# Reordering the last units of the first attention layer, with the queue conditions and the feed-forward plan that follow from the new order

A Trainium2 kernel in Tile, reviewed for correctness before it was run.

## The reference

~~~python
import numpy as np
import jax
import jax.numpy as jnp
def _softmax(x, axis=-1):
    return jax.nn.softmax(x, axis=axis)
def _gelu(x):
    return jax.nn.gelu(x, approximate=True)
def _silu(x):
    return jax.nn.silu(x)
def _sigmoid(x):
    return jax.nn.sigmoid(x)
def _layernorm(x, axis=-1, eps=1e-05):
    m = jnp.mean(x, axis=axis, keepdims=True)
    v = jnp.var(x, axis=axis, keepdims=True)
    return (x - m) / jnp.sqrt(v + eps)
def _scatter_add(tgt, idx, src, axis=0):
    return tgt.at[idx].add(src)
def _segment_sum(src, seg, n):
    return jax.ops.segment_sum(src, seg, n)
kernel_name = 'mk_seq_preln_d2_jaxref_r8_d6b3ec'
def setup_inputs(seed: int=0):
    np.random.seed(seed)
    _w = jnp.asarray
    def _L0_attn_setup():
        import jax, jax.numpy as jnp
        import numpy as np
        B, S, E, H, Dh = (2, 256, 128, 16, 64)
        key = jax.random.key(seed)
        ks = jax.random.split(key, 8)
        w = 0.02
        return {'x': jax.random.normal(ks[0], (B, S, E), jnp.float32), 'Wq': jax.random.normal(ks[1], (H, Dh, E), jnp.float32) * w, 'bq': jax.random.normal(ks[2], (H, Dh), jnp.float32) * w, 'Wk': jax.random.normal(ks[3], (H, Dh, E), jnp.float32) * w, 'bk': jax.random.normal(ks[4], (H, Dh), jnp.float32) * w, 'Wv': jax.random.normal(ks[5], (H, Dh, E), jnp.float32) * w, 'bv': jax.random.normal(ks[6], (H, Dh), jnp.float32) * w, 'proj': jax.random.normal(ks[7], (H * Dh, E), jnp.float32) * w}
    _L0_attn_in = _L0_attn_setup()
    def _L0_ffn_setup():
        import jax, jax.numpy as jnp
        import numpy as np
        B, C, D, O = (4, 512, 128, 128)
        PROJ = 32
        RANKS = [1, 2, 4, 8]
        E = len(RANKS)
        CLAMP_MAX = float(np.log(1.0 / 0.01))
        def _l2norm(v, axis):
            return v / jnp.maximum(jnp.linalg.norm(v, axis=axis, keepdims=True), 1e-12)
        key = jax.random.key(seed)
        ks = jax.random.split(key, 16)
        inp = {'x': jax.random.normal(ks[0], (B, C, D), dtype=jnp.float32), 'W': jax.random.normal(ks[1], (O, D), dtype=jnp.float32) / np.sqrt(D), 'Wp': jax.random.normal(ks[2], (PROJ, D), dtype=jnp.float32) / np.sqrt(D), 'bp': jnp.zeros((PROJ,), dtype=jnp.float32), 'sim': jax.random.normal(ks[3], (PROJ, E), dtype=jnp.float32) * 0.01, 'temp': jnp.full((1,), np.log(1.0 / 0.5), dtype=jnp.float32)}
        for i, r in enumerate(RANKS):
            inp[f'Wd{i}'] = jax.random.normal(ks[4 + 2 * i], (r, D), dtype=jnp.float32) / r
            inp[f'Wu{i}'] = jax.random.normal(ks[5 + 2 * i], (O, r), dtype=jnp.float32) * 0.01
        return inp
    _L0_ffn_in = _L0_ffn_setup()
    def _L1_attn_setup():
        import jax, jax.numpy as jnp
        import numpy as np
        NUM_HEADS = 16
        key = jax.random.key(seed)
        k1, k2, k3, k4 = jax.random.split(key, 4)
        d_model = 128
        B, S = (4, 256)
        scale = 1.0 / np.sqrt(d_model)
        x = jax.random.normal(k1, (B, S, d_model), dtype=jnp.float32)
        W_k = jax.random.normal(k2, (d_model, d_model), dtype=jnp.float32) * scale
        W_v = jax.random.normal(k3, (d_model, d_model), dtype=jnp.float32) * scale
        W_o = jax.random.normal(k4, (d_model, d_model), dtype=jnp.float32) * scale
        return {'x': x, 'W_k': W_k, 'W_v': W_v, 'W_o': W_o}
    _L1_attn_in = _L1_attn_setup()
    def _L1_ffn_setup():
        import jax, jax.numpy as jnp
        import numpy as np
        B, T, C = (2, 64, 128)
        I = 512
        E = 8
        K = 2
        key = jax.random.key(seed)
        ks = jax.random.split(key, 8)
        s = 0.02
        return {'x': jax.random.normal(ks[0], (B, T, C), jnp.float32), 'Wr1': jax.random.normal(ks[1], (C, C // 4), jnp.float32) * s, 'br1': jnp.zeros((C // 4,), jnp.float32), 'Wr2': jax.random.normal(ks[2], (C // 4, E), jnp.float32) * s, 'br2': jnp.zeros((E,), jnp.float32), 'Ws1': jax.random.normal(ks[3], (C, I), jnp.float32) * s, 'bs1': jnp.zeros((I,), jnp.float32), 'Ws2': jax.random.normal(ks[4], (I, C), jnp.float32) * s, 'bs2': jnp.zeros((C,), jnp.float32), 'We1': jax.random.normal(ks[5], (E, C, I), jnp.float32) * s, 'be1': jnp.zeros((E, I), jnp.float32), 'We2': jax.random.normal(ks[6], (E, I, C), jnp.float32) * s, 'be2': jnp.zeros((E, C), jnp.float32)}
    _L1_ffn_in = _L1_ffn_setup()
    _d = {'L0_attn_x': _L0_attn_in['x'], 'L0_attn_Wq': _L0_attn_in['Wq'], 'L0_attn_bq': _L0_attn_in['bq'], 'L0_attn_Wk': _L0_attn_in['Wk'], 'L0_attn_bk': _L0_attn_in['bk'], 'L0_attn_Wv': _L0_attn_in['Wv'], 'L0_attn_bv': _L0_attn_in['bv'], 'L0_attn_proj': _L0_attn_in['proj'], 'L0_ffn_W': _L0_ffn_in['W'], 'L0_ffn_Wp': _L0_ffn_in['Wp'], 'L0_ffn_bp': _L0_ffn_in['bp'], 'L0_ffn_sim': _L0_ffn_in['sim'], 'L0_ffn_temp': _L0_ffn_in['temp'], 'L0_ffn_Wd0': _L0_ffn_in['Wd0'], 'L0_ffn_Wu0': _L0_ffn_in['Wu0'], 'L0_ffn_Wd1': _L0_ffn_in['Wd1'], 'L0_ffn_Wu1': _L0_ffn_in['Wu1'], 'L0_ffn_Wd2': _L0_ffn_in['Wd2'], 'L0_ffn_Wu2': _L0_ffn_in['Wu2'], 'L0_ffn_Wd3': _L0_ffn_in['Wd3'], 'L0_ffn_Wu3': _L0_ffn_in['Wu3'], 'L1_attn_W_k': _L1_attn_in['W_k'], 'L1_attn_W_v': _L1_attn_in['W_v'], 'L1_attn_W_o': _L1_attn_in['W_o'], 'L1_ffn_Wr1': _L1_ffn_in['Wr1'], 'L1_ffn_br1': _L1_ffn_in['br1'], 'L1_ffn_Wr2': _L1_ffn_in['Wr2'], 'L1_ffn_br2': _L1_ffn_in['br2'], 'L1_ffn_Ws1': _L1_ffn_in['Ws1'], 'L1_ffn_bs1': _L1_ffn_in['bs1'], 'L1_ffn_Ws2': _L1_ffn_in['Ws2'], 'L1_ffn_bs2': _L1_ffn_in['bs2'], 'L1_ffn_We1': _L1_ffn_in['We1'], 'L1_ffn_be1': _L1_ffn_in['be1'], 'L1_ffn_We2': _L1_ffn_in['We2'], 'L1_ffn_be2': _L1_ffn_in['be2']}
    _x0 = _d['L0_attn_x']
    _d['L0_attn_x'] = jax.random.normal(jax.random.fold_in(jax.random.key(seed), 1), (2, 1024, 128), dtype=_x0.dtype)
    del _x0
    return _d
def reference(L0_attn_x, L0_attn_Wq, L0_attn_bq, L0_attn_Wk, L0_attn_bk, L0_attn_Wv, L0_attn_bv, L0_attn_proj, L0_ffn_W, L0_ffn_Wp, L0_ffn_bp, L0_ffn_sim, L0_ffn_temp, L0_ffn_Wd0, L0_ffn_Wu0, L0_ffn_Wd1, L0_ffn_Wu1, L0_ffn_Wd2, L0_ffn_Wu2, L0_ffn_Wd3, L0_ffn_Wu3, L1_attn_W_k, L1_attn_W_v, L1_attn_W_o, L1_ffn_Wr1, L1_ffn_br1, L1_ffn_Wr2, L1_ffn_br2, L1_ffn_Ws1, L1_ffn_bs1, L1_ffn_Ws2, L1_ffn_bs2, L1_ffn_We1, L1_ffn_be1, L1_ffn_We2, L1_ffn_be2):
    def _L0_attn_ref(x, Wq, bq, Wk, bk, Wv, bv, proj):
        import jax, jax.numpy as jnp
        import numpy as np
        B, S, E, H, Dh = (2, 256, 128, 16, 64)
        b, s, e = x.shape
        h, dh, _ = Wq.shape
        scale = jnp.sqrt(jnp.asarray(dh, x.dtype))
        q = jnp.einsum('bse,hde->bhsd', x, Wq) + bq[None, :, None, :]
        k = jnp.einsum('bse,hde->bhsd', x, Wk) + bk[None, :, None, :]
        v = jnp.einsum('bse,hde->bhsd', x, Wv) + bv[None, :, None, :]
        causal = jnp.triu(jnp.ones((s, s), bool), 1)
        scores = jnp.einsum('bhsd,bhtd->bhst', q, k) / scale
        scores = jnp.where(causal[None, None], -jnp.inf, scores)
        att = jax.nn.softmax(scores, axis=-1) / scale
        z = jnp.einsum('bhst,bhtd->bhsd', att, v)
        z = z.reshape(b, s, h * dh)
        return z @ proj
    def _L0_ffn_ref(x, W, Wp, bp, sim, temp, Wd0, Wu0, Wd1, Wu1, Wd2, Wu2, Wd3, Wu3):
        import jax, jax.numpy as jnp
        import numpy as np
        B, C, D, O = (4, 512, 128, 128)
        PROJ = 32
        RANKS = [1, 2, 4, 8]
        E = len(RANKS)
        CLAMP_MAX = float(np.log(1.0 / 0.01))
        def _l2norm(v, axis):
            return v / jnp.maximum(jnp.linalg.norm(v, axis=axis, keepdims=True), 1e-12)
        base = jnp.einsum('bcd,od->bco', x, W)
        xf = x.reshape(-1, x.shape[-1])
        proj = _l2norm(xf @ Wp.T + bp, axis=1)
        simn = _l2norm(sim, axis=0)
        scale = jnp.exp(jnp.minimum(temp, CLAMP_MAX))
        logits = proj @ simn * scale
        lw = jax.nn.softmax(logits, axis=1)
        top1 = jnp.argmax(lw, axis=1)
        ret = jnp.where(jnp.arange(E)[None, :] == top1[:, None], lw, 0.0)
        ret = ret.reshape(x.shape[0], x.shape[1], E)
        downs = (Wd0, Wd1, Wd2, Wd3)
        ups = (Wu0, Wu1, Wu2, Wu3)
        l = jnp.stack([jnp.einsum('bcr,or->bco', jnp.einsum('bcd,rd->bcr', x, d), u) for d, u in zip(downs, ups)], axis=2)
        res = jnp.sum(ret[..., None] * l, axis=2)
        return base + res
    def _L1_attn_ref(x, W_k, W_v, W_o):
        import jax, jax.numpy as jnp
        import numpy as np
        NUM_HEADS = 16
        B, S, D = x.shape
        H = NUM_HEADS
        dk = D // H
        inv_sqrt_dk = 1.0 / jnp.sqrt(jnp.asarray(dk, dtype=x.dtype))
        Q = (x @ W_k.T).reshape(B, S, H, dk).transpose(0, 2, 1, 3)
        sq_norm = jnp.sum(Q * Q, axis=-1, keepdims=True)
        dot = jnp.einsum('bhsk,bhtk->bhst', Q, Q)
        squared_dist = sq_norm - 2.0 * dot + sq_norm.transpose(0, 1, 3, 2)
        scores = -squared_dist * inv_sqrt_dk
        attn = jax.nn.softmax(scores, axis=-1)
        context_q = jnp.einsum('bhst,bhtk->bhsk', attn, Q)
        Wq_h = W_k.reshape(H, dk, D)
        Wv_h = W_v.reshape(H, dk, D)
        merged = jnp.einsum('hkd,hvd->hkv', Wq_h, Wv_h)
        attn_out = jnp.einsum('bhsk,hkv->bhsv', context_q, merged) * inv_sqrt_dk
        attn_out = attn_out.transpose(0, 2, 1, 3).reshape(B, S, D)
        return attn_out @ W_o.T
    def _L1_ffn_ref(x, Wr1, br1, Wr2, br2, Ws1, bs1, Ws2, bs2, We1, be1, We2, be2):
        import jax, jax.numpy as jnp
        import numpy as np
        B, T, C = (2, 64, 128)
        I = 512
        E = 8
        K = 2
        Bb, Tt, Cc = x.shape
        xf = x.reshape(-1, Cc)
        logits = jax.nn.relu(xf @ Wr1 + br1) @ Wr2 + br2
        gates = jax.nn.softmax(logits, axis=-1)
        tg, ti = jax.lax.top_k(gates, K)
        tg = jax.nn.softmax(tg / K, axis=-1)
        out = jax.nn.silu(xf @ Ws1 + bs1) @ Ws2 + bs2
        for e in range(E):
            h = jax.nn.silu(xf @ We1[e] + be1[e]) @ We2[e] + be2[e]
            w = jnp.sum(tg * (ti == e), axis=-1)
            out = out + w[:, None] * h
        return out.reshape(Bb, Tt, Cc)
    x = L0_attn_x
    x = x + _L0_attn_ref(_layernorm(x, axis=-1), L0_attn_Wq, L0_attn_bq, L0_attn_Wk, L0_attn_bk, L0_attn_Wv, L0_attn_bv, L0_attn_proj)
    x = x + _L0_ffn_ref(_layernorm(x, axis=-1), L0_ffn_W, L0_ffn_Wp, L0_ffn_bp, L0_ffn_sim, L0_ffn_temp, L0_ffn_Wd0, L0_ffn_Wu0, L0_ffn_Wd1, L0_ffn_Wu1, L0_ffn_Wd2, L0_ffn_Wu2, L0_ffn_Wd3, L0_ffn_Wu3)
    x = x + _L1_attn_ref(_layernorm(x, axis=-1), L1_attn_W_k, L1_attn_W_v, L1_attn_W_o)
    x = x + _L1_ffn_ref(_layernorm(x, axis=-1), L1_ffn_Wr1, L1_ffn_br1, L1_ffn_Wr2, L1_ffn_br2, L1_ffn_Ws1, L1_ffn_bs1, L1_ffn_Ws2, L1_ffn_bs2, L1_ffn_We1, L1_ffn_be1, L1_ffn_We2, L1_ffn_be2)
    return x
_drawn_inputs = setup_inputs
def setup_inputs(seed=0):
    import zlib
    import numpy as np
    out = dict(_drawn_inputs(seed))
    spreads = {'L0_ffn_bp': (0.0, 0.8),
     'L1_ffn_br1': (0.0, 0.437),
     'L1_ffn_br2': (0.0, 0.1),
     'L1_ffn_bs1': (0.0, 0.577),
     'L1_ffn_bs2': (0.0, 0.1),
     'L1_ffn_be1': (0.0, 0.745),
     'L1_ffn_be2': (0.0, 0.1)}
    factors = {'L0_attn_Wq': 8.0,
     'L0_attn_bq': 8.0,
     'L0_attn_Wk': 8.0,
     'L0_attn_bk': 64.0,
     'L0_attn_Wv': 8.0,
     'L0_attn_bv': 8.0,
     'L0_attn_proj': 8.0,
     'L0_ffn_Wp': 3.074,
     'L0_ffn_sim': 2.953,
     'L0_ffn_Wd0': 3.693,
     'L0_ffn_Wu0': 3.311,
     'L0_ffn_Wd1': 5.465,
     'L0_ffn_Wu1': 5.701,
     'L0_ffn_Wd2': 7.928,
     'L0_ffn_Wu2': 7.901,
     'L0_ffn_Wd3': 8.0,
     'L0_ffn_Wu3': 8.0,
     'L1_ffn_Wr1': 2.755}
    for name, (base, spread) in spreads.items():
        noise = np.random.default_rng([zlib.crc32(name.encode()), seed]).standard_normal(out[name].shape)
        drawn = base * np.exp(spread * noise) if base else spread * noise
        out[name] = jnp.asarray(drawn.astype(out[name].dtype))
    for name, factor in factors.items():
        out[name] = (out[name] * factor).astype(out[name].dtype)
    return out
~~~

## The kernel before

This version passed the check below.

Parts that the change does not touch are left out, as marked.

~~~python
import math
from contextlib import ExitStack, contextmanager
import concourse.bass as bass
import concourse.tile as tile
from concourse import mybir
from concourse.masks import make_identity
from concourse._compat import with_exitstack
FP = mybir.dt.float32
AF = mybir.ActivationFunctionType
ALU = mybir.AluOpType
AX = mybir.AxisListType
P = 128
EPS = 1e-5
NEG = -1e30
@with_exitstack
def two_layers(ctx: ExitStack, tc: tile.TileContext, a: dict, out: bass.AP):
    nc = tc.nc
    V, S, G, T = nc.vector, nc.scalar, nc.gpsimd, nc.tensor
    B, SEQ, D = a["L0_attn_x"].shape
    H, DH, _ = a["L0_attn_Wq"].shape
    NC = H * DH // P
    NB = SEQ // P
    NT = B * NB
    TOK = B * SEQ
    NG = TOK // 512
    ranks = [a[f"L0_ffn_Wd{i}"].shape[0] for i in range(4)]
    roff = [sum(ranks[:i]) for i in range(4)]
    NR = sum(ranks)
    NP = a["L0_ffn_Wp"].shape[0]
    H1, DK = 16, 8
    NE, _, I = a["L1_ffn_We1"].shape
    NF = I // P
    NH = a["L1_ffn_Wr1"].shape[1]
    const = ctx.enter_context(tc.tile_pool(name="const", bufs=1))
    xnp = ctx.enter_context(tc.tile_pool(name="xnp", bufs=2))
    work = ctx.enter_context(tc.tile_pool(name="work", bufs=3))
    small = ctx.enter_context(tc.tile_pool(name="small", bufs=4))
    banks = {}
    @contextmanager
    def dealt(waits="pool", **tags):
        assert sum(n * size for n, size in tags.values()) == 8
        with tc.tile_pool(name="ps", bufs=1, space=bass.MemoryType.PSUM, reuse_waits=waits) as pool:
            banks.update(pool=pool, tags=tags)
            yield
    def bank(tag):
        n, size = banks["tags"][tag]
        return banks["pool"].tile([P, size, 512], FP, tag=tag, name=f"{tag}p", bufs=n)
# ... lines 48 to 57 left out
    x = const.tile([P, NT, D], FP, name="x")
# ... lines 59 to 62 left out
    ident = const.tile([P, P], FP, name="ident")
    make_identity(nc, ident)
    NS = (2 * SEQ + NE * (P - 1)) // P
    dram = ctx.enter_context(tc.tile_pool(name="dram", bufs=1, space=bass.MemoryType.DRAM))
    rows = [dram.tile([SEQ, D], FP, name=f"rows{b}") for b in range(B)]
    given = [dram.tile([NS * P, D], FP, name=f"given{b}") for b in range(B)]
    def rsqrt_parts(y, v, least, op):
        c = small.tile(list(v.shape), FP, tag="rsq", name="rsq")
        def bound():
            V.tensor_scalar(c, v, least, None, op)
        def guess():
            S.activation(y, c, AF.Ln)
# ... lines 75 to 84 left out
    def layernorm_T():
        xnT = xnp.tile([P, TOK], FP, tag="xnT", name="xnT")
        for g in range(NG):
            mv = small.tile([P, 4, 2], FP, tag="mv", name="mv")
            for j in range(4):
                st = small.tile([P, V.BN_STATS_DIM], FP, tag="st", name="st")
                V.bn_stats(st, x[:, 4 * g + j, :])
                V.bn_aggr(mv[:, j, :], st)
            rstd = small.tile([P, 4], FP, tag="rstd", name="rstd")
            rsqrt(rstd, mv[:, :, 1], EPS, ALU.add)
            t = tr()
            for j in range(4):
                xn = work.tile([P, D], FP, tag="xn", name="xn")
# ... lines 98 to 109 left out
    wkT = const.tile([P, D], FP, name="wkT")
    m2 = const.tile([P, D], FP, name="m2")
    iota = const.tile([P, 1, NE], FP, name="iota")
    for e in range(NE):
        G.memset(iota[:, :, e : e + 1], float(NE - e))
    wr1 = const.tile([P, NH], FP, name="wr1")
    br1 = const.tile([NH, 1], FP, name="br1")
    wr2 = const.tile([NH, NE], FP, name="wr2")
    br2 = const.tile([P, 1, NE], FP, name="br2")
    be1 = const.tile([P, (NE + 1) * NF], FP, name="be1")
    be2 = const.tile([NE + 1, D], FP, name="be2")
    NQ = H1 // 4
    side_of = const.tile([P, 4], FP, name="side_of")
    pre = ExitStack()
    pp0 = pre.enter_context(tc.tile_pool(name="pre", bufs=1, side="right"))
    own = [pp0.tile([P, NB, H1, 32], FP, name="own0")]
    lT, rT = [[pp0.tile([P, SEQ], FP, name=f"{k}T0{g}") for g in range(2)] for k in "lr"]
# ... lines 127 to 131 left out
    def prepare(b, c, one, on, scratch):
        n = b * NB + 4 * c
        L = own[b][:, 4 * c : 4 * c + 4]
        w = {}
        def rows():
# ... lines 137 to 139 left out
            q3 = qp.rearrange("p j (h k) -> p (j h) k", k=DK)
            (S.copy if on is S else V.tensor_copy)(flat(L, slice(0, DK)), q3)
            w["sq"] = scratch()
            G.tensor_tensor(w["sq"], flat(L, slice(0, DK)), flat(L, slice(0, DK)), ALU.mult)
        def squares():
            nsq = small.tile([P, 4 * H1], FP, tag="nsq", name="nsq", bufs=1)
            V.tensor_reduce(nsq, w["sq"], AX.X, ALU.add, negate=True)
            V.tensor_copy(flat(L, slice(DK, DK + 2)), bcast(nsq, 2, [P, 4 * H1, 2]))
        def turn(g, one=one, on=on):
# ... lines 149 to 152 left out
            for k, dst in enumerate((lT[b][g], rT[b][g])):
                dst = dst[:, c * 512 : (c + 1) * 512]
                by, plus = side_of[:, 2 * k : 2 * k + 1], side_of[:, 2 * k + 1 : 2 * k + 2]
                if on is S:
                    S.activation(dst, t, AF.Identity, bias=plus, scale=by)
                else:
                    V.tensor_scalar(dst, t, by, plus, ALU.mult, ALU.add)
        return rows, squares, lambda *of: lambda: turn(*of)
    mid = ctx.enter_context(ExitStack())
    side = mid.enter_context(tc.tile_pool(name="side", bufs=1))
    W = NR + 4 + NP
    wall = side.tile([P, D + W], FP, name="wall")
    brow = side.tile([P, 1, W], FP, name="brow")
    wu = side.tile([P, 2, D], FP, name="wu")
    G.memset(wu, 0.0)
    downs = [side.tile([P, P], FP, name=f"down{i}") for i in range(2)]
# ... lines 169 to 171 left out
    with ExitStack() as l0:
        wp = l0.enter_context(tc.tile_pool(name="l0w", bufs=1))
        wqkvT = wp.tile([P, 3, H * DH], FP, name="wqkvT")
        RH = SEQ // H
        M2 = H // 2
        assert 2 * DH == P and 2 * RH == P and NC == NB and NB == 8
        proj = wp.tile([P, M2, D], FP, name="proj")
        bz = wp.tile([P, H], FP, name="bz")
        bqk = wp.tile([P, 2 * NC], FP, name="bqk")
        mask = wp.tile([P, SEQ], FP, name="mask")
# ... lines 182 to 188 left out
        qkv = l0.enter_context(tc.tile_pool(name="qkv", bufs=3))
        zp = l0.enter_context(tc.tile_pool(name="zp", bufs=3))
        early = l0.enter_context(ExitStack())
        early.enter_context(dealt(big=(2, 2), tr=(2, 1), acc=(2, 1)))
        stage = early.enter_context(tc.tile_pool(name="stage", bufs=1))
        nat = []
        for i, k in enumerate("qkv"):
            w = stage.tile([P, NC, D], FP, name=f"nat_{k}")
# ... lines 197 to 201 left out
        bnat = stage.tile([2 * NC, P], FP, name="bnat")
# ... lines 203 to 207 left out
        vnat = stage.tile([H, 2, DH], FP, name="vnat")
# ... lines 209 to 216 left out
        for k, src in names.items():
            raw[k] = stage.tile(list(src.shape), FP, name=f"raw_{k}")
            nc.gpsimd.dma_start(raw[k], src)
        raw["wd"] = stage.tile([NR, D], FP, name="raw_wd")
        raw["wu"] = stage.tile([P, P], FP, name="raw_wu")
# ... lines 222 to 229 left out
        simI = stage.tile([NP, 4 + NP], FP, name="simI")
        nc.gpsimd.dma_start(simI[:, :4], a["L0_ffn_sim"])
        bp = stage.tile([NP, 1], FP, name="bp")
        nc.gpsimd.dma_start(bp, a["L0_ffn_bp"].unsqueeze(1))
        temp = stage.tile([P, 1], FP, name="temp")
# ... lines 235 to 239 left out
        raw["be1"] = stage.tile([(NE + 1) * NF, P], FP, name="raw_be1")
# ... lines 241 to 245 left out
        xn2T = xnp.tile([P, TOK], FP, tag="xnT", name="xn2T")
# ... lines 247 to 253 left out
        def sides_of_rows():
            row = stage.tile([P, 4, 4, 32], FP, name="row")
# ... lines 256 to 264 left out
        def small_weights():
# ... lines 266 to 276 left out
            sq = stage.tile([NP, 4], FP, name="simsq")
            V.tensor_tensor(sq, sim, sim, ALU.mult)
            ones = stage.tile([NP, P], FP, name="ones")
# ... lines 280 to 282 left out
            colscale = stage.tile([P, 4], FP, name="colscale")
            rsqrt(colscale, t[:, 0, :4], 1e-24, ALU.max)
            V.tensor_scalar(temp, temp, float(math.log(1.0 / 0.01)), None, ALU.min)
            S.activation(temp, temp, AF.Exp)
            V.tensor_scalar(colscale, colscale, temp, None, ALU.mult)
            t = tr()
            mm(t[:, 0, :4], raw["wp"], sim)
            V.tensor_tensor(wall[:, sc : sc + 4], t[:, 0, :4], colscale, ALU.mult)
            V.tensor_copy(simI[:, 4:], ident[:NP, :NP])
            V.tensor_scalar(ones, ones, bp, None, ALU.mult)
            t = tr()
            mm(t[:, 0, : 4 + NP], ones, simI)
# ... lines 295 to 297 left out
            wvT = stage.tile([P, D], FP, name="wvT")
            woT = stage.tile([P, D], FP, name="woT")
            transposed(wvT, raw["wv"])
            transposed(woT, raw["wo"])
            bd = stage.tile([P, D], FP, name="bd")
            t = tr()
            mm(t[:, 0, :], wvT, wkT)
            V.tensor_scalar(bd, t[:, 0, :], 1.0 / math.sqrt(DK), None, ALU.mult)
            bd3 = bd.rearrange("p (h k) -> p h k", k=DK)
            G.affine_select(
# ... lines 308 to 317 left out
        SC = 1.0 / math.sqrt(DH)
        def project(unit):
            b, c = divmod(unit["n"], NC)
            q = unit["q"] = qkv.tile([P, NB, 2, DH], FP, tag="q", name="q")
            k = unit["k"] = qkv.tile([P, SEQ], FP, tag="k", name="k")
            v = unit["v"] = qkv.tile([P, NB, P], FP, tag="v", name="v", bufs=4)
# ... lines 324 to 337 left out
            def do_k(j, xs):
                t = heads(1, xs)
                V.tensor_scalar(k[:, bass.ts(j, 512)], t, bqk[:, NC + c : NC + c + 1], None, ALU.add)
            def do_v(j, xs):
                t = acc()
# ... lines 343 to 353 left out
        def scores(it):
            i, unit = it["i"], it["unit"]
            n = (i + 1) * P
            it["sc"] = [bank("sc").rearrange("p c q -> p (c q)")[:, :n] for hh in range(2)]
            for o in range(0, n, 512):
                w = min(512, n - o)
                for hh in range(2):
                    hs = slice(hh * DH, (hh + 1) * DH)
                    mm(
                        it["sc"][hh][:, o : o + w],
                        unit["q"][hs, i].rearrange("p r u -> p (r u)"), unit["k"][hs, o : o + w],
                    )
        def weigh(it):
            n = (it["i"] + 1) * P
            it["sum"] = small.tile([P, 2], FP, tag="sums", name="sums")
            it["p"] = []
            for hh in range(2):
                nmax = small.tile([P, 1], FP, tag="nmax", name="nmax")
                p = pp.tile([P, SEQ], FP, tag=f"p{hh}", name=f"p{hh}")
# ... lines 373 to 381 left out
        def divide(it):
            n = (it["i"] + 1) * P
            r = small.tile([P, 2], FP, tag="rz", name="rz")
# ... lines 385 to 388 left out
        def flip(it, *heads):
            i, g = it["i"], it["i"] // 2
            group = it["group"]
            for hh in heads:
                if i % 2 == 0:
                    group["pT", hh] = tp.tile(
# ... lines 395 to 409 left out
        def attend(group):
            g, unit = group["g"], group["unit"]
            v = unit["v"]
            z = zs[:, 256 * (g // 2) : 256 * (g // 2) + 256]
            def head(hh):
# ... lines 415 to 423 left out
            def leave():
                zT, c = unit["zT"], unit["n"] % NC
                V.tensor_tensor(
                    zT[:, :, :, 16 * g : 16 * g + 16].rearrange("p m h q -> p h q m"),
                    z.rearrange("p (h q m) -> p h q m", h=2, m=M2),
                    bz[:, 2 * c : 2 * c + 2].unsqueeze(2).unsqueeze(3).to_broadcast([P, 2, 16, M2]), ALU.add,
                )
                if g == 3:
                    ends.append(unit)
            if g < 2:
                return [lambda: (head(0), head(1), leave())]
            return [lambda: head(0), lambda: (head(1), leave())]
        def finish(unit):
            o2 = acc()
            n, zT = unit["n"], unit["zT"]
            for m in range(M2):
                for hh in range(2):
                    mm(
                        o2[hh * DH : (hh + 1) * DH, 0, :], zT[:, m, hh, :], proj[:, m, :],
                        start=m == 0, stop=m == M2 - 1,
                    )
            V.tensor_tensor(x[:, n, :], o2[:, 0, :], x[:, n, :], ALU.add)
        def measure(pair, j):
            st = small.tile([P, V.BN_STATS_DIM], FP, tag="st", name="st")
            V.bn_stats(st, x[:, pair["n0"] + j, :])
            V.bn_aggr(pair["mv"][:, j, :], st)
        def normed(pair, both):
            n0 = pair["n0"]
            def first():
                pair["mv"] = small.tile([P, 2, 2], FP, tag="mv2", name="mv2")
                measure(pair, 0)
            def start():
                measure(pair, 1)
                pair["rstd"] = small.tile([P, 2], FP, tag="rstd2", name="rstd2")
# ... lines 458 to 461 left out
            def end():
                pair["parts"][2]()
                xn = pair["xn"] = side.tile([P, 2, D], FP, tag="xn2", name="xn2", bufs=2)
                for j in range(2):
                    G.tensor_scalar(
                        xn[:, j, :], x[:, n0 + j, :], pair["mv"][:, j, 0:1], pair["rstd"][:, j : j + 1],
                        ALU.subtract, ALU.mult,
                    )
            return ([first] if both else []) + [start, guess, end]
        def turned(xs, dst):
            t = spare[0]()
# ... lines 473 to 477 left out
        def tokens(lhsT, rhs, n, tag):
# ... lines 479 to 483 left out
            o = side.tile([P, 2, n], FP, tag=tag, name=tag)
# ... lines 485 to 487 left out
        def feed_forward(n0):
            pair = {"n0": n0}
            pair["mv"] = small.tile([P, 2, 2], FP, tag="mv2", name="mv2")
            x2 = x[:, n0 : n0 + 2, :]
            def turn():
                xT = pair["xT"] = side.tile([P, 2 * P], FP, tag="xT", name="xT")
                turned(pair["xn"], xT)
            def project():
                pair["o"] = tokens(lambda j: pair["xT"][:, bass.ts(j, P)], lambda j: wall, D + W, "o")
            def split():
                o = pair["o"]
                G.tensor_tensor(x2, x2, o[:, :, :D], ALU.add)
                r = pair["r"] = side.tile([P, 2, W], FP, tag="r", name="r")
                G.tensor_tensor(r, o[:, :, D:], brow.to_broadcast([P, 2, W]), ALU.add)
                p2 = pair["p2"] = side.tile([P, 2, NP], FP, tag="p2", name="p2")
                G.tensor_tensor(p2, r[:, :, NR + 4 :], r[:, :, NR + 4 :], ALU.mult)
            def rank():
                red = pair["red"] = small.tile([P, 2], FP, tag="red2", name="red2")
                V.tensor_reduce(red, pair["p2"], AX.X, ALU.add)
                pair["norm"] = small.tile([P, 2], FP, tag="norm2", name="norm2")
                pair["parts"] = rsqrt_parts(pair["norm"], red, 1e-24, ALU.max)
                pair["parts"][0]()
            def guess_norm():
                pair["parts"][1]()
            def scale():
                pair["parts"][2]()
                lg = pair["lg"] = small.tile(s2, FP, tag="lg2", name="lg2")
                V.tensor_tensor(lg, pair["r"][:, :, NR : NR + 4], bcast(pair["norm"], 2, s2), ALU.mult)
            def order():
                lg = pair["lg"]
                top = small.tile([P, 2], FP, tag="top2", name="top2")
                hot = pair["hot"] = small.tile(s2, FP, tag="hot2", name="hot2")
                V.tensor_reduce(top, lg, AX.X, ALU.max)
                V.tensor_tensor(hot, lg, bcast(top, 2, s2), ALU.is_equal)
                V.tensor_tensor(lg, lg, bcast(top, 2, s2), ALU.subtract)
            def soften():
                S.activation(pair["lg"], pair["lg"], AF.Exp)
            def choose():
                red, hot, lg, r = pair["red"], pair["hot"], pair["lg"], pair["r"]
                V.tensor_tensor(hot, hot, iota[:, :, :4].to_broadcast(s2), ALU.mult)
                V.tensor_reduce(red, hot, AX.X, ALU.max)
                V.tensor_tensor(hot, hot, bcast(red, 2, s2), ALU.is_equal)
                V.tensor_tensor(hot, hot, lg, ALU.mult)
                V.tensor_reduce(red, lg, AX.X, ALU.add)
                V.reciprocal(red, red)
                V.tensor_tensor(hot, hot, bcast(red, 2, s2), ALU.mult)
            def weight():
                hot, r = pair["hot"], pair["r"]
                d = pair["d"] = downs[(n0 // 2) % 2]
                for e in range(4):
                    part = slice(roff[e], roff[e] + ranks[e])
                    V.tensor_tensor(
                        d.rearrange("p (t k) -> p t k", t=2)[:, :, part], r[:, :, part],
                        hot[:, :, e : e + 1].to_broadcast([P, 2, ranks[e]]), ALU.mult,
                    )
            def turn_down():
                dT = pair["dT"] = side.tile([P, P], FP, tag="dT", name="dT")
                turned(pair["d"].unsqueeze(1), dT)
            def up():
                pair["u"] = tokens(lambda j: pair["dT"], lambda j: wu[:, j, :], D, "u")
            def add():
                G.tensor_tensor(x2, x2, pair["u"], ALU.add)
            def turn_again():
                turned(pair["xn"], xn2T[:, n0 * P : (n0 + 2) * P])
            start, guess, end = normed(pair, False)
            first2, start2, guess2, end2 = normed(pair, True)
            plan = [
                (4, start), (5, guess), (6, end), (14, turn), (17, project), (17, split), (18, rank),
                (19, guess_norm), (20, scale), (22, order), (23, soften), (24, choose), (24, weight),
                (25, turn_down), (29, up), (29, add), (30, first2), (32, start2), (33, guess2), (34, end2),
                (37, turn_again),
            ]
            if n0 >= NT - 6:
                plan = [
                    (4, start), (5, guess), (6, end), (7, turn), (8, project), (8, split), (10, rank),
                    (11, guess_norm), (12, scale), (12, order), (13, soften), (14, choose), (14, weight),
                    (15, turn_down), (16, up), (16, add), (18, first2), (18, start2), (19, guess2), (20, end2),
                    (21, turn_again),
                ]
            if n0 >= NT - 4:
                plan = [(at - 2, f) for at, f in plan]
            firsts = (guess, turn, project, guess_norm, soften, turn_down, up, guess2, turn_again)
            return pair, [(at, f in firsts, f) for at, f in plan]
        def scratch():
            q = qkv.tile([P, NB, 2, DH], FP, tag="q", name="sq").rearrange("p i r u -> p (i r u)")
            return q[:, : 4 * H1 * DK].rearrange("p (n k) -> p n k", k=DK)
        def ahead():
            (rows0, squares0, turn0), (rows1, squares1, turn1) = [
                prepare(0, c, acc, S, scratch) for c in range(2)
            ]
            turns.extend([turn0, turn1])
            return [rows0, lambda: (squares0(), rows1()), lambda: (squares1(), turn0(0)())] + [
                turn1(0), turn0(1), turn1(1)
            ]
        units = [{"n": n} for n in range(B * NC)]
        for unit in units:
            groups = [{"g": g, "unit": unit} for g in range(NB // 2)]
            unit["items"] = [{"unit": unit, "group": groups[i // 2], "i": i} for i in range(NB)]
        items = []
        for n in range(-1, len(units)):
            for i in range(4):
                if n >= 0:
                    items.append(units[n]["items"][4 + i])
                if n + 1 < len(units):
                    items.append(units[n + 1]["items"][i])
        transposed(bz, vnat.rearrange("h r d -> h (r d)"))
        V.tensor_scalar(bz, bz, SC, None, ALU.mult)
        V.tensor_scalar(bqk[:, :NC], bqk[:, :NC], -SC, None, ALU.mult)
        small_weights()
        sides_of_rows()
        early.close()
        pp = l0.enter_context(tc.tile_pool(name="pp", bufs=3))
        tp = l0.enter_context(tc.tile_pool(name="tp", bufs=1))
        l0.enter_context(dealt(sc=(2, 2), flip=(1, 2), z=(1, 1), acc=(1, 1)))
        for piece in project(units[0]):
            piece()
        zs = bank("z")[:, 0, :]
        longs, shorts, later, ends = [], [], [], []
        LAG = 2
        order = {
            mybir.EngineType.PE, mybir.EngineType.DVE, mybir.EngineType.Activation, mybir.EngineType.Pool
        }
        l0.enter_context(tc.manual_schedule(engines=order))
        fill(own[0], G)
        n = 0
        events = {}
        turns = []
        pair = None
        while n < len(items) + LAG or longs or shorts or ends or later:
            it = items[n] if n < len(items) else None
            old = items[n - LAG] if LAG <= n < len(items) + LAG else None
            now = events.pop(n, [])
            if it and it["i"] == 0:
                u = it["unit"]["n"]
                it["unit"]["zT"] = zp.tile([P, M2, 2, RH], FP, tag="zT", name="zT")
                later += project(units[u + 1]) if u + 1 < len(units) else ahead()
            both = old and old["i"] < 4
            if old:
                flip(old, *range(1 + both))
                keep(old, 0)
            if 1 <= n <= len(items):
                divide(items[n - 1])
            if it:
                scores(it)
            if old:
                if not both:
                    flip(old, 1)
                keep(old, 1)
            for first, f in now:
                if first:
                    f()
            if it:
                weigh(it)
            for first, f in now:
                if not first:
                    f()
            if shorts and (not it or it["i"] >= 4):
                shorts.pop(0)()
            if longs and (not it or it["i"] < 4 or it["unit"] is units[-1]):
                longs.pop(0)()
            if ends and (not it or it["i"] == 2 or it["unit"] is units[-1]):
                unit = ends.pop(0)
                finish(unit)
                if unit["n"] % 2 == 0:
                    pair, plan = feed_forward(unit["n"])
                    events.setdefault(n + 6, []).append((False, lambda pair=pair: measure(pair, 0)))
                else:
                    for at, first, f in plan:
                        events.setdefault(n + at, []).append((first, f))
            elif later and not (it and it["i"] == 5):
                later.pop(0)()
            if old and old["i"] % 2:
                (longs if old["i"] >= 4 else shorts).extend(attend(old["group"]))
            n += 1
    sides = [e for at in sorted(events) for e in sorted(events[at], key=lambda e: not e[0])]
    def first_max(hot, top, l, red, shape):
        V.tensor_reduce(top, l, AX.X, ALU.max)
        V.tensor_tensor(hot, l, bcast(top, 2, shape), ALU.is_equal)
        V.tensor_tensor(hot, hot, iota[:, :, : shape[2]].to_broadcast(shape), ALU.mult)
        V.tensor_reduce(red, hot, AX.X, ALU.max)
        V.tensor_tensor(hot, hot, bcast(red, 2, shape), ALU.is_equal)
    s8 = [P, NB, NE]
    xnT1 = []
    shared = {}
    def route(b, one, rp, cst):
        n0 = b * NB
        r = {}
        shared.setdefault("rp", rp)
        new = lambda k, shape, dt=FP: r.setdefault(k, rp.tile(shape, dt, name=f"{k}_{b}"))
        tokens = lambda c: slice((n0 + 4 * c) * P, (n0 + 4 * c + 4) * P)
        def stats(c):
            mv = r["mv"] if c else new("mv", [P, NB, 2])
            for j in range(4 * c, 4 * c + 4):
                st = small.tile([P, V.BN_STATS_DIM], FP, tag="st", name="st")
                V.bn_stats(st, x[:, n0 + j, :])
                V.bn_aggr(mv[:, j, :], st)
        def bound():
            new("rstd", [P, NB])
            r["parts"] = rsqrt_parts(r["rstd"], r["mv"][:, :, 1], EPS, ALU.add)
            r["parts"][0]()
        def guess():
            r["parts"][1]()
        def refine():
            r["parts"][2]()
            new("xn", [P, NB, D])
        def normal(c):
            for j in range(4 * c, 4 * c + 4):
                G.tensor_scalar(
                    r["xn"][:, j, :], x[:, n0 + j, :], r["mv"][:, j, 0:1], r["rstd"][:, j : j + 1],
                    ALU.subtract, ALU.mult,
                )
            nc.sync.dma_start(
                rows[b][4 * c * P : 4 * (c + 1) * P, :].rearrange("(j p) e -> p j e", p=P),
                r["xn"][:, 4 * c : 4 * c + 4, :],
            )
        def turn(c):
            if not xnT1:
                xnT1.append(xnp.tile([P, TOK], FP, tag="xnT", name="xnT1"))
            t = one()
            for j in range(4):
                T.transpose(t[:, j, :], r["xn"][:, 4 * c + j, :], ident)
            V.tensor_copy(xnT1[0][:, tokens(c)], t.rearrange("p j q -> p (j q)"))
        def hidden(c):
            t = one().rearrange("p j q -> p (j q)")
            mm(t[:NH, :], wr1, xnT1[0][:, tokens(c)])
            hT = r["hT"] = rp.tile([NH, 512], FP, tag="rh", name="rh", bufs=1)
            V.tensor_scalar(hT, t[:NH, :], br1, 0.0, ALU.add, ALU.max)
        def logits(c):
            t = one()
            lg = r["lg"] if c else new("lg", s8)
            for j in range(4):
                mm(t[:, j, :NE], r["hT"][:, bass.ts(j, P)], wr2)
            V.tensor_tensor(
# ... lines 721 to 752 left out
        def place():
# ... lines 754 to 762 left out
            V.tensor_reduce(first, cmp, AX.X, ALU.add)
            V.tensor_scalar(nt, first, float(P), None, ALU.mult)
            V.tensor_tensor(rk[:, :NB, :], rk[:, :NB, :], bcast(nt, 1, s8), ALU.add)
        def slots():
# ... lines 767 to 772 left out
        def tiles():
# ... lines 774 to 779 left out
            V.tensor_reduce(place, ge, AX.X, ALU.add)
            V.tensor_scalar(place, place, -float(P), None, ALU.mult)
            V.tensor_tensor(place, place, at, ALU.add)
        def numbers():
# ... lines 784 to 789 left out
        def mark(i0):
            for i in range(i0, i0 + 4):
                V.tensor_scalar(
                    r["hot"][:, i, :], cst["lane"], r["place"][:, i : i + 1], None, ALU.is_equal
                )
        def table():
# ... lines 796 to 801 left out
        def fetch(q):
            xs = r.setdefault("xs", {})[q] = shared["rp"].tile([P, 4, D], FP, tag="xs", name="xs", bufs=3)
            for j in range(min(4, NS - 4 * q)):
                G.indirect_dma_start(
                    out=xs[:, j, :], out_offset=None, in_=rows[b][:, :],
                    in_offset=bass.IndirectOffsetOnAxis(ap=r["from"][:, 4 * q + j : 4 * q + j + 1], axis=0),
                )
        r["fetch"] = fetch
        def owners():
# ... lines 811 to 816 left out
            V.tensor_reduce(e, g, AX.X, ALU.add)
            V.tensor_scalar(new("row", [1, NS], mybir.dt.int32), e, float(EW), None, ALU.mult)
        def differ():
            V.tensor_tensor(r["top1"], r["top1"], r["top0"], ALU.subtract)
        def soften_two():
            S.activation(r["top1"], r["top1"], AF.Exp, scale=0.5)
        def weights():
            a0, a1 = r["top0"], r["top1"]
            V.tensor_scalar(a0, a1, 1.0, None, ALU.add)
            V.reciprocal(a0, a0)
            V.tensor_tensor(a1, a1, a0, ALU.mult)
# ... lines 828 to 846 left out
    def aside():
        for _ in range(min(3, len(sides))):
            first, f = sides.pop(0)
            f()
            if first:
                return
    late = ctx.enter_context(tc.tile_pool(name="late", bufs=1))
    EW = I + NF * D + NF
    wx = late.tile([P, NE, EW], FP, name="wx")
    ws1 = late.tile([P, I], FP, name="ws1")
    ws2 = late.tile([P, NF, D], FP, name="ws2")
    cst = {
        k: late.tile(shape, FP, name=k) for k, shape in (
# ... lines 860 to 881 left out
    with ExitStack() as l1:
        lp = l1.enter_context(tc.tile_pool(name="l1", bufs=1))
        ep = l1.enter_context(tc.tile_pool(name="ep", bufs=3))
        own.append(lp.tile([P, NB, H1, 32], FP, name="own1"))
        fill(own[1], G)
        first = ExitStack()
        fq = first.enter_context(tc.tile_pool(name="first", bufs=1, side="right"))
        for k, sT in (("l", lT), ("r", rT)):
            sT[0] += [fq.tile([P, SEQ], FP, name=f"{k}T0{g}") for g in range(2, NQ)]
            sT.append([lp.tile([P, SEQ], FP, name=f"{k}T1{g}") for g in range(NQ)])
# ... lines 892 to 900 left out
        def weigh(it):
            b, g, half, tt = it["at"]
            e = ep.tile([P, 4, 512], FP, tag="e", name="e", bufs=2)
# ... lines 904 to 911 left out
        def gather(it):
# ... lines 913 to 921 left out
            if tt == NB - 1:
                cs = ep.tile([P, 4, P], FP, tag="cs", name="cs", bufs=2)
                V.tensor_copy(cs, state["c"])
                return cs
            return None
        ctxs = {}
        def settle(it, cs):
# ... lines 929 to 933 left out
            r = small.tile([P, 16, 1], FP, tag="rc", name="rc")
            V.reciprocal(r, t4[:, :, DK + 2 : DK + 3])
            if g == 0:
                ctxs[b, half] = ep.tile([P, 4, NQ, 4 * DK], FP, tag="ctx", name="ctx", bufs=2)
# ... lines 938 to 947 left out
            def turn():
# ... lines 949 to 951 left out
                w["cT"] = ep.tile([P, 4, P], FP, tag="cT", name="cT", bufs=1)
# ... lines 953 to 962 left out
        for c in range(2):
            rows1, squares1, turn1 = prepare(
                1, c, tr, V, lambda: ep.tile([P, 4 * H1, DK], FP, tag="cs", name="sq", bufs=2)
            )
            rest += [rows1, squares1] + [turn1(g) for g in range(NQ)]
        items = [
            {"at": (b, g, half, tt)}
            for b in range(B)
# ... lines 971 to 975 left out
        def biases():
            V.tensor_copy(
                wx[:, :, I + NF * D :], be1[:, : NE * NF].rearrange("p (e f) -> p e f", e=NE)
            )
        done = None
        pieces = []
        l1.enter_context(tc.manual_schedule(engines=order))
        after = []
        for n in range(len(items) + 4):
            if n == len(items) // 2 + 1:
                first.close()
                pre.close()
                r0 = ctx.enter_context(tc.tile_pool(name="r0", bufs=1, side="right"))
                routed[0], pieces = route(0, tr, r0, cst)
                pieces += [biases, lambda: routed[0]["fetch"](0), lambda: routed[0]["fetch"](1)]
            if n < len(items):
                weigh(items[n])
            if done is not None:
                after = settle(*done)
                done = None
            elif after:
                after.pop(0)()
            elif soon and (n % 2 or not sides):
                soon.pop(0)()
            elif sides:
                aside()
            elif rest:
                rest.pop(0)()
            elif n > len(items) // 2 + 3 and pieces:
                pieces.pop(0)()
            if 1 <= n <= len(items):
                cs = gather(items[n - 1])
                if cs is not None:
                    done = (items[n - 1], cs)
    with ExitStack() as f1:
        f1.enter_context(dealt(up=(4, 1), tr=(2, 1), acc=(2, 1)))
        fp = f1.enter_context(tc.tile_pool(name="f1", bufs=1))
        oview = out.rearrange("b (n p) e -> p (b n) e", p=P)
        hidden = f1.enter_context(tc.tile_pool(name="hidden", bufs=2))
# ... lines 1015 to 1020 left out
        def stage(job):
            if "g" not in job:
                row = nc.values_load(
                    routed[job["b"]]["row"][0:1, job["t"] : job["t"] + 1], engines=[mybir.EngineType.DVE],
                    min_val=0, max_val=(NE - 1) * EW, skip_runtime_bounds_check_because="it is a count of comparisons with NE - 1 experts",
                )
                w = job["w"] = fp.tile([P, EW], FP, tag="w", name="w", bufs=4)
                V.tensor_copy(w, wxf[:, bass.ds(row, EW)])
        def turn(job):
            if "g" not in job and job["t"] % 4 == 0:
# ... lines 1031 to 1035 left out
                xsT = returned["xsT"] = fp.tile([P, 4, P], FP, tag="xsT", name="xsT", bufs=2)
                V.tensor_copy(xsT[:, :n, :], t[:, :n, :])
            if "g" not in job:
                job["x"] = returned["xsT"][:, job["t"] % 4, :]
        def up(job):
            if "g" in job:
                h = job["h"] = hidden.tile([P, NF, 512], FP, tag="h", name="h")
# ... lines 1043 to 1046 left out
            else:
                w = job["w"]
                h = job["h"] = hidden.tile([P, NF, P], FP, tag="hs", name="hs", bufs=3)
# ... lines 1050 to 1056 left out
        def down(job):
            h = job["h"]
            if "g" in job:
# ... lines 1060 to 1068 left out
                o = fp.tile([P, 4, D], FP, tag="out", name="out", bufs=2)
# ... lines 1070 to 1079 left out
            if t % 4 == 3 or t == NS - 1:
                q, n = t - t % 4, t % 4 + 1
                y = fp.tile([P, 4, D], FP, tag="y", name="y", bufs=3)
# ... lines 1083 to 1086 left out
        def fetch(b, j):
            y = returned[b, j] = fp.tile([P, 2, D], FP, tag="back", name="back", bufs=4)
            for k in range(2):
                G.indirect_dma_start(
                    out=y[:, k, :], out_offset=None, in_=given[b][:, :],
                    in_offset=bass.IndirectOffsetOnAxis(ap=routed[b]["idx"][:, k, j : j + 1], axis=0),
                )
# ... lines 1094 to 1102 left out
        NQS = -(-NS // 4)
        for i in range(2, 2 * NQS):
            b, q = divmod(i, NQS)
            n = 4 * (i - 3) if i < NQS else NS - 2 * (NQS + 3 - i) if i < NQS + 3 else NS + 4 * (i - NQS - 3)
            at(max(n, 0), lambda b, q: routed[b]["fetch"](q), b, q)
        for j in range(NB):
# ... lines 1109 to 1120 left out
        stage(jobs[1])
        for n in range(len(jobs) + 1):
            if n + 1 < len(jobs):
                turn(jobs[n + 1])
            if n < len(jobs):
                up(jobs[n])
            if n + 2 < len(jobs):
                stage(jobs[n + 2])
            if n:
                down(jobs[n - 1])
            for f in after.get(n, []):
                f()
            for _ in range(min(2, len(pieces))):
                pieces.pop(0)()
_INS = [
# ... lines 1136 to 1142 left out
def kernel(**inputs):
# ... lines 1144 to 1150 left out
    for name in _INS:
        v = _np.ascontiguousarray(inputs[name])
        arrays[f"in_{name}_dram"] = v
        args[name] = nc.dram_tensor(
# ... lines 1155 to 1157 left out
    out = nc.dram_tensor("out_0_dram", shape, _mybir.dt.from_np(_np.dtype("float32")), kind="ExternalOutput").ap()
# ... lines 1159 to 1163 left out
~~~

## The change

The software-pipelined attention loop normally interleaves the long items of one unit with the short items of the next, which leaves the last unit's long items alone at the end. The new order runs units 14 and 15's long items back to back and then closes with unit 15's short items 2, 3, 0, 1, so that the drain after the last item is cheap. The index `tail` marks where this begins: from there the `longs` and `ends` queues are emptied on every step and the `ahead()` work for the next layer is queued. The compressed feed-forward plan is moved two steps earlier for all of the last three pairs.

~~~diff
--- before.py
+++ after.py
@@ -563,9 +563,8 @@
                     (11, guess_norm), (12, scale), (12, order), (13, soften), (14, choose), (14, weight),
                     (15, turn_down), (16, up), (16, add), (18, first2), (18, start2), (19, guess2), (20, end2),
                     (21, turn_again),
                 ]
-            if n0 >= NT - 4:
                 plan = [(at - 2, f) for at, f in plan]
             firsts = (guess, turn, project, guess_norm, soften, turn_down, up, guess2, turn_again)
             return pair, [(at, f in firsts, f) for at, f in plan]
         def scratch():
@@ -587,10 +586,12 @@
         for n in range(-1, len(units)):
             for i in range(4):
                 if n >= 0:
                     items.append(units[n]["items"][4 + i])
-                if n + 1 < len(units):
+                if n + 2 < len(units):
                     items.append(units[n + 1]["items"][i])
+        items += [units[-1]["items"][i] for i in (2, 3, 0, 1)]
+        tail = items.index(units[-2]["items"][4])
         transposed(bz, vnat.rearrange("h r d -> h (r d)"))
         V.tensor_scalar(bz, bz, SC, None, ALU.mult)
         V.tensor_scalar(bqk[:, :NC], bqk[:, :NC], -SC, None, ALU.mult)
         small_weights()
@@ -616,12 +617,14 @@
         while n < len(items) + LAG or longs or shorts or ends or later:
             it = items[n] if n < len(items) else None
             old = items[n - LAG] if LAG <= n < len(items) + LAG else None
             now = events.pop(n, [])
-            if it and it["i"] == 0:
+            if it and "zT" not in it["unit"]:
                 u = it["unit"]["n"]
                 it["unit"]["zT"] = zp.tile([P, M2, 2, RH], FP, tag="zT", name="zT")
-                later += project(units[u + 1]) if u + 1 < len(units) else ahead()
+                later += project(units[u + 1]) if u + 1 < len(units) else []
+            if n == tail:
+                later += ahead()
             both = old and old["i"] < 4
             if old:
                 flip(old, *range(1 + both))
                 keep(old, 0)
@@ -642,11 +645,11 @@
                 if not first:
                     f()
             if shorts and (not it or it["i"] >= 4):
                 shorts.pop(0)()
-            if longs and (not it or it["i"] < 4 or it["unit"] is units[-1]):
+            if longs and (it is None or it["i"] < 4 or n >= tail):
                 longs.pop(0)()
-            if ends and (not it or it["i"] == 2 or it["unit"] is units[-1]):
+            if ends and (it is None or it["i"] == 2 or n >= tail):
                 unit = ends.pop(0)
                 finish(unit)
                 if unit["n"] % 2 == 0:
                     pair, plan = feed_forward(unit["n"])
~~~

## The check

The check is the build for the chip, then a run in the instruction-level simulator with its race detector on. The run must end, and the outputs must be finite and agree with the reference within bounds. The ways it can end:

A. it passes
B. a data race: two accesses to the same memory (SBUF, PSUM or DRAM) that nothing orders, a PSUM bank conflict among them
C. a semaphore race: a wait that different increments can meet, or an increment or clear that is not ordered with a wait and can change what the wait sees
D. deadlock or hang: instructions wait on each other for ever, whether the build finds the cycle, the simulator stops, or the run times out
E. NaN or inf turns up in an output or on the way
F. wrong values: finite, but they differ from the reference by more than the check allows
G. a read of memory that was never written or still holds another tile's data, or an access out of bounds
H. the build refuses the kernel: no space, an operand or instruction that the hardware rules do not allow, or a check of the builder such as low-precision accumulation
I. the chip stops the program with an error

## The review, before the run

**Order of items.** With 16 units, `if n + 2 < len(units)` drops the short items of unit 15 from the interleave. Indices 0 to 115 are unchanged, so `tail` is 116.
- 116–119 are u14 i4..7.
- 120–123 are u15 i4..7.
- 124–127 are u15 i2, i3, i0, i1.

All 128 items occur once. Group members (2k, 2k+1) stay even-first, so the `pT` tile made at `i % 2 == 0` exists for the odd item.

**zT of unit 15 (least trusted).** `leave()` writes 16 of the 64 columns per group: `zT[:, :, :, 16 * g : 16 * g + 16]`. `finish` reads all 64 through `zT[:, m, hh, :]`. The only gate between them is `if g == 3: ends.append(unit)`, which takes group 3 to be the last to leave. The diff does not touch that line, yet unit 15 now runs its groups in the order 2, 3, 1, 0.

Step by step, with `LAG = 2`:
- n=123: old is u15 i5, so group 2's two pieces join `longs`. They are popped at 124 and 125, and group 2 leaves at 125.
- n=125: old is u15 i7, so group 3's two pieces join `longs`.
- n=126: `head(0)` of group 3 runs.
- n=127: `head(1), leave()` runs and `ends` receives unit 15. In the same step `if ends and (... or n >= tail)` holds, so `finish(units[15])` is issued.
- n=127, end of step: old is u15 i3, and only now does group 1 join `shorts`. It is popped at 128.
- n=129: group 0 joins `shorts`. It is popped at 130.

So the matmuls of `finish` read columns 0–31 of this `zT` before any write of this tile has touched them. Tile can only order accesses as traced. The later `leave()` calls become write-after-read and cannot repair the order, and nothing calls `finish` for unit 15 again.

`zp` has three `zT` buffers and every slot has held an earlier unit's full tile. Columns 0–31 therefore still belong to an earlier tile, and the simulator refuses such a read. If it did not, x for token block 15 would be finite and wrong.

**Earlier stops considered.**
- Slots of `pT`: the long groups of u14 and u15 are flipped from n=118, 120, 122, 124 and attended at 120–121, 122–123, 124–125, 126–127. At most three are live, as in the old interleave. Group 1 then group 0 at n=128 repeats the n=4 pattern of unit 0, which already built.
- q, k, v of unit 15: `project(units[15])` is queued at n=109, as before. The first use moves later, from n=117 to n=120.
- `ahead()` scratch in tag `q`: it is queued at 116 instead of 117. Unit 13's q was last read at 114 and unit 14's at 119. No release depends on later code.
- `"zT" not in it["unit"]` fires once per unit, for unit 15 at its i4.
- z bank: g1 and g0 share half 0, g2 and g3 share half 1, and each is read by `leave()` before reuse in program order.
- Plans: pair 10 finishes at 105 and ends at 124. Pair 12 starts at 120. `xn2` has two buffers, and pair 10's first was consumed at 110.
- Pair 14: `measure(pair, 0)` is put in `events[129]` at 123. `start` lands in the same list later, so the order holds.
- `finish` for u13 (n=118) and u14 (n=123) follows all four of their groups, because those units keep the order 0, 1, 2, 3.
- Space is unchanged: no tile was added or enlarged.
- Numerics are untouched for units 0 to 14.

The remaining doubt is only how the early read shows itself: a refused read, or finite wrong values.

A 2, B 2, C 1, D 3, E 3, F 5, G 83, H 1, I 0 (per cent)

Forecast: G

## The result

The version deadlocked.

~~~text
DeadlockException: Deadlock detected!
Tile r_7358 (needed by I-7359, InstTensorTensor from kernel.py::501) is waiting for a slot of tag 'r' (without tag= or offset=, a tile's tag is its name) of pool 'side' (bufs=1); all of that tag's slots are held by r_7010.
If the tiles on a line above must be live at the same time, raise bufs= for their tag or give some of them another tag.
  line 1162, in kernel: with _tile.TileContext(nc) as tc:
~~~

## The repair

A later version passed the same check. Against the failing version:

~~~diff
--- before.py
+++ after.py
@@ -422,19 +422,20 @@
                             start=j == 0, stop=j == 2 * g + 1,
                         )
             def leave():
                 zT, c = unit["zT"], unit["n"] % NC
                 V.tensor_tensor(
                     zT[:, :, :, 16 * g : 16 * g + 16].rearrange("p m h q -> p h q m"),
                     z.rearrange("p (h q m) -> p h q m", h=2, m=M2),
                     bz[:, 2 * c : 2 * c + 2].unsqueeze(2).unsqueeze(3).to_broadcast([P, 2, 16, M2]), ALU.add,
                 )
-                if g == 3:
+                unit["left"] -= 1
+                if not unit["left"]:
                     ends.append(unit)
             if g < 2:
                 return [lambda: (head(0), head(1), leave())]
             return [lambda: head(0), lambda: (head(1), leave())]
         def finish(unit):
             o2 = acc()
             n, zT = unit["n"], unit["zT"]
             for m in range(M2):
                 for hh in range(2):
@@ -551,18 +552,25 @@
                 turned(pair["xn"], xn2T[:, n0 * P : (n0 + 2) * P])
             start, guess, end = normed(pair, False)
             first2, start2, guess2, end2 = normed(pair, True)
             plan = [
                 (4, start), (5, guess), (6, end), (14, turn), (17, project), (17, split), (18, rank),
                 (19, guess_norm), (20, scale), (22, order), (23, soften), (24, choose), (24, weight),
                 (25, turn_down), (29, up), (29, add), (30, first2), (32, start2), (33, guess2), (34, end2),
                 (37, turn_again),
             ]
+            if n0 == NT - 8:
+                plan = [
+                    (4, start), (5, guess), (6, end), (9, turn), (13, project), (13, split), (14, rank),
+                    (15, guess_norm), (16, scale), (18, order), (19, soften), (20, choose), (20, weight),
+                    (21, turn_down), (25, up), (25, add), (26, first2), (26, start2), (27, guess2), (28, end2),
+                    (29, turn_again),
+                ]
             if n0 >= NT - 6:
                 plan = [
                     (4, start), (5, guess), (6, end), (7, turn), (8, project), (8, split), (10, rank),
                     (11, guess_norm), (12, scale), (12, order), (13, soften), (14, choose), (14, weight),
                     (15, turn_down), (16, up), (16, add), (18, first2), (18, start2), (19, guess2), (20, end2),
                     (21, turn_again),
                 ]
                 plan = [(at - 2, f) for at, f in plan]
             firsts = (guess, turn, project, guess_norm, soften, turn_down, up, guess2, turn_again)
@@ -572,19 +580,19 @@
             return q[:, : 4 * H1 * DK].rearrange("p (n k) -> p n k", k=DK)
         def ahead():
             (rows0, squares0, turn0), (rows1, squares1, turn1) = [
                 prepare(0, c, acc, S, scratch) for c in range(2)
             ]
             turns.extend([turn0, turn1])
             return [rows0, lambda: (squares0(), rows1()), lambda: (squares1(), turn0(0)())] + [
                 turn1(0), turn0(1), turn1(1)
             ]
-        units = [{"n": n} for n in range(B * NC)]
+        units = [{"n": n, "left": NB // 2} for n in range(B * NC)]
         for unit in units:
             groups = [{"g": g, "unit": unit} for g in range(NB // 2)]
             unit["items"] = [{"unit": unit, "group": groups[i // 2], "i": i} for i in range(NB)]
         items = []
         for n in range(-1, len(units)):
             for i in range(4):
                 if n >= 0:
                     items.append(units[n]["items"][4 + i])
                 if n + 2 < len(units):
@@ -638,19 +646,19 @@
                 keep(old, 1)
             for first, f in now:
                 if first:
                     f()
             if it:
                 weigh(it)
             for first, f in now:
                 if not first:
                     f()
-            if shorts and (not it or it["i"] >= 4):
+            if shorts and (it is None or it["i"] >= 4 or n >= tail):
                 shorts.pop(0)()
             if longs and (it is None or it["i"] < 4 or n >= tail):
                 longs.pop(0)()
             if ends and (it is None or it["i"] == 2 or n >= tail):
                 unit = ends.pop(0)
                 finish(unit)
                 if unit["n"] % 2 == 0:
                     pair, plan = feed_forward(unit["n"])
                     events.setdefault(n + 6, []).append((False, lambda pair=pair: measure(pair, 0)))
~~~

## Which parts matter

Each of these was run through the same check:

- only the part of the repair at lines 560 to 560 (from `if n0 >= NT - 6:`) of the failing version: read memory that it had not written, or went out of bounds ("RuntimeError: Attempt to read data for sbuf tensor zT_7983 (id: 1144) accessed memory that's potentially conflicting with /   - zT_6125 (line 630, id: 890)")
- only the part of the repair at lines 581 to 581 (from `units = [{"n": n} for n in range(B * NC)]`) of the failing version: deadlocked, as before
- only the part of the repair at lines 647 to 647 (from `if shorts and (not it or it["i"] >= 4):`) of the failing version: deadlocked, as before
- the repair without its part at lines 431 to 431 (from `if g == 3:`) of the failing version: read memory that it had not written, or went out of bounds ("RuntimeError: Attempt to read data for sbuf tensor zT_7983 (id: 1144) accessed memory that's potentially conflicting with /   - zT_6125 (line 630, id: 890)")
- the repair without its part at lines 560 to 560 (from `if n0 >= NT - 6:`) of the failing version: deadlocked, as before
- the repair without its part at lines 647 to 647 (from `if shorts and (not it or it["i"] >= 4):`) of the failing version: passed the check

## Why

**The fault.** The feed-forward plans of two neighbouring pairs now overlap on a tile with one buffer. The diff drops the line `if n0 >= NT - 4:`, so `plan = [(at - 2, f) for at, f in plan]` now runs for every pair with `n0 >= NT - 6`. NT is 16, so pair 10 moves two steps earlier. Pair 8 keeps the long plan.

**The count.** In the interleaved region, group 3 of unit u leaves at step 15+8u, and `finish` runs at the next `it["i"] == 2`, which is step 17+8u. So `finish(9)` runs at step 89 and `finish(11)` at step 105, as in the version before.

- Pair 8: `(17, split)` writes `r` at step 106. `(24, weight)` reads it last at step 113.
- Pair 10 before: `(8, split)` fell at step 113. Pair 8's events entered that list at step 89 and pair 10's at step 105, and neither function is in `firsts`. `weight` therefore came before `split`, with no step to spare.
- Pair 10 after: `split` falls at 105+6 = 111.

**The deadlock.** In code order there are three points. The holder's first write is at step 106, the waiter's first write at step 111, and the holder's last read at step 113. `r` comes from `side`, which has `bufs=1`. Pair 10's `r` therefore waits for a slot that is freed only by `weight` of pair 8, traced after it. Counting back from the repair's line 551 puts line 501 on `G.tensor_tensor(r, o[:, :, D:], ...)`, the instruction the message names. No other neighbouring pairs overlap on `r` by this count: pair 10's last read is at 117 and pair 12's write at 124.

A later read alone need not block, because it is on another engine. `manual_schedule(engines=order)` includes Pool and DVE. If it keeps each engine in code order, Pool stops at this write. Some DVE work ahead of `weight` must then depend on Pool work behind the stopped write. That link must lie in lines left out, or in a rule of the scheduler that is not shown.

**What the repair does.** The block `if n0 == NT - 8:` gives pair 8 a shorter plan: `split` at 89+13 = 102 and `weight` at 89+20 = 109. The last read now precedes pair 10's write at 111. This cures the overlap, and the runs agree. Without this block the kernel still deadlocks. With this block alone the deadlock is gone.

**A second fault.** With that block alone the check stops on `zT_7983`, a read of bytes that still belong to another `zT`. Unit 15 runs its groups in the order 2, 3, 1, 0, but `if g == 3: ends.append(unit)` takes group 3 as the last. `finish` of unit 15 then reads columns that groups 0 and 1 have not written. `unit["left"] -= 1` with `if not unit["left"]:` waits for all four groups. The initial value `"left": NB // 2` is needed to use it; the repair without that line was not run. Without the line 431 part the same read fails, so this part is a cure as well.

**No part in it.** The change to the `shorts` condition can be left out and the check still passes.

**Not settled.** The link that keeps DVE from reaching `weight` is not shown. Raising `bufs` for `r`, as the message suggests, was not run.

## On a chip

The deadlock stops the build at `with _tile.TileContext(nc) as tc:`, so no program reaches the chip; this rests on the tool's message. The early `zT` read behind it is wrong program order, so by the code a chip would combine bytes left by another tile and give wrong values; that was not run.

## The review in hindsight

The review named a real fault. Unit 15 is finished before groups 0 and 1 have written `zT`, and the run with only the line 560 part stops on exactly that read. It was not the first stop, so the letter was wrong.

The step that went wrong is the bullet "Plans: pair 10 finishes at 105 and ends at 124. Pair 12 starts at 120." It compares the shifted pair 10 with the pair after it, and only `xn2` is counted there. Pair 8, the one ahead of it, was never set against it, although only pair 10 of these two had moved. "Space is unchanged: no tile was added or enlarged" is true of sizes but says nothing of lifetimes.

The code shows the overlap before any run, though not the link that turns it into a deadlock. `r` is in `side` with `bufs=1`, is written in `split` and is still read in `weight`. Pair 8 has `finish` at 89, so `weight` is at 113. Pair 10 has `finish` at 105, the date the review already had, so `split` is at 111 after the shift and was at 113 before it. The old margin was zero steps.

The part on `zT` was right. It traced which group leaves last and compared that with `if g == 3`.

## What to carry to other kernels

When a change moves one entry of a hand-written pipeline plan, count first write and last read of every single-buffered tag against both neighbours, including the neighbour whose plan did not change. A margin of zero steps that worked through list order alone is lost as soon as the next writer moves a step earlier against the last read.

When items are reordered, look for conditions that name a particular index as the last one and replace them with a count of what is left. After finding one fault, keep checking what the build would meet before it, since a deadlock over slots comes before any simulated read.
